# A change to a kernel

A Trainium2 kernel in Tile for eight cores. Each change is traced through the code before it is run; then its result is given, and at the end why.

## The inputs

From the reference program:

~~~python
kernel_name = 'mk_seq_postln_d1_jaxref_r8_d09752'
~~~

The reference program's inputs, by name, type and shape, before any split over the cores:

~~~text
L0_attn_x: bfloat16 [16, 256, 128]
L0_attn_w_q: bfloat16 [128, 128]
L0_attn_w_k: bfloat16 [128, 32]
L0_attn_w_v: bfloat16 [128, 32]
L0_attn_w_o: bfloat16 [128, 128]
L0_ffn_ln1_g: bfloat16 [128]
L0_ffn_ln1_b: bfloat16 [128]
L0_ffn_ln2_g: bfloat16 [128]
L0_ffn_ln2_b: bfloat16 [128]
L0_ffn_wq: bfloat16 [128, 128]
L0_ffn_bq: bfloat16 [128]
L0_ffn_wk: bfloat16 [128, 128]
L0_ffn_bk: bfloat16 [128]
L0_ffn_wv: bfloat16 [128, 128]
L0_ffn_bv: bfloat16 [128]
L0_ffn_wo: bfloat16 [128, 128]
L0_ffn_bo: bfloat16 [128]
L0_ffn_gate_w: bfloat16 [128, 8]
L0_ffn_gate_b: bfloat16 [8]
L0_ffn_w1: bfloat16 [8, 128, 512]
L0_ffn_b1: bfloat16 [8, 512]
L0_ffn_w2: bfloat16 [8, 512, 128]
L0_ffn_b2: bfloat16 [8, 128]
~~~

## The kernel

This version passes the check below.

~~~python
import numpy as np
import ml_dtypes
from concourse import mybir
from concourse.libnrt import PhysicalAddress, logical_to_physical_core_id
from concourse.replica_groups import get_dma_mask_from_physical
F32 = mybir.dt.float32
F16 = mybir.dt.float16
BF16 = mybir.dt.bfloat16
U32 = mybir.dt.uint32
AF = mybir.ActivationFunctionType
ALU = mybir.AluOpType
EPS = 1e-5
CAP = 50.0
SHIFT = 45.0
RS8 = 1.0 / np.sqrt(8.0)
def input_shard_spec():
    return {"L0_attn_x": (("core_a", "core_b", "hbm"), None, None)}
def _consts():
    p = np.arange(128)
    ident = np.eye(128)
    blk = (p[:, None] // 8 == p[None, :] // 8) / 8.0
    tri = (p[:, None] <= p[None, :]) * 1.0
    inv = 1.0 / 10000.0 ** (np.arange(0, 8, 2) / 8.0)
    pos = np.arange(256)
    d = p % 8
    ang = pos[None, :] * inv[d % 4][:, None]
    cos = np.cos(ang)
    sin = np.sin(ang) * np.where(d < 4, -1.0, 1.0)[:, None]
    masks = (((p[:, None] % 32) // 8) == np.arange(4)[None, :]) * 1.0
    c16 = np.concatenate([cos, sin, blk, ident], axis=1).astype(np.float16)
    cb = np.concatenate([ident, tri], axis=1).astype(ml_dtypes.bfloat16)
    c32 = masks.astype(np.float32)
    return c16, cb, c32
def kernel(tc, ins, outs):
    nc = tc.nc
    out = outs[0]
    g = {k[len("L0_"):]: v for k, v in ins.items()}
    c16_np, cb_np, c32_np = _consts()
    c16_d = nc.inline_tensor(c16_np, name="c16_table")
    cb_d = nc.inline_tensor(cb_np, name="cb_table")
    c32_d = nc.inline_tensor(c32_np, name="c32_table")
    from contextlib import ExitStack
    with ExitStack() as st:
        cp = st.enter_context(tc.sbuf_pool(name="cp", bufs=1))
        wp = st.enter_context(tc.sbuf_pool(name="wp", bufs=2))
        ps = st.enter_context(tc.psum_pool(name="ps", bufs=1))
        nc.scalar.preload_act_table_set("natural_log_exp_and_others")
        x_tok = cp.tile([128, 4, 128], BF16, name="x_tok")
        xin = g["attn_x"][:, :, :].rearrange("b (q p) d -> p (b q) d", p=128)
        nc.sync.dma_start(out=x_tok[:, 0:2, :], in_=xin[:, 0:2, :])
        cb = cp.tile([128, 256], BF16, name="cb")
        nc.scalar.dma_start(out=cb[:], in_=cb_d[:, :])
        wqkv = cp.tile([128, 192], BF16, name="wqkv")
        nc.sync.dma_start(out=wqkv[:, 128:160], in_=g["attn_w_k"][:, :])
        nc.scalar.dma_start(out=wqkv[:, 0:128], in_=g["attn_w_q"][:, :])
        nc.sync.dma_start(out=x_tok[:, 2:4, :], in_=xin[:, 2:4, :])
        c16 = cp.tile([128, 768], F16, name="c16")
        nc.scalar.dma_start(out=c16[:], in_=c16_d[:, :])
        c32 = cp.tile([128, 4], F32, name="c32")
        nc.sync.dma_start(out=c32[:], in_=c32_d[:, :])
        nc.sync.dma_start(out=wqkv[:, 160:192], in_=g["attn_w_v"][:, :])
        rows = cp.tile([8, 128], BF16, name="rows")
        for i, n in enumerate(("ln1_g", "ln1_b", "ln2_g", "ln2_b", "bq", "bk", "bv", "bo")):
            nc.gpsimd.dma_start(out=rows[i:i + 1, :], in_=g["ffn_" + n][:].unsqueeze(0))
        wo = cp.tile([128, 128], BF16, name="wo")
        nc.sync.dma_start(out=wo[:], in_=g["attn_w_o"][:, :])
        fqkv = cp.tile([128, 3, 128], BF16, name="fqkv")
        for i, n in enumerate(("wk", "wq", "wv")):
            nc.sync.dma_start(out=fqkv[:, i, :], in_=g["ffn_" + n][:, :])
        fwo = cp.tile([128, 128], BF16, name="fwo")
        nc.sync.dma_start(out=fwo[:], in_=g["ffn_wo"][:, :])
        gw = cp.tile([128, 8], BF16, name="gw")
        nc.sync.dma_start(out=gw[:], in_=g["ffn_gate_w"][:, :])
        bo_b = cp.tile([128, 128], BF16, name="bo_b")
        nc.sync.dma_start(out=bo_b[:], in_=g["ffn_bo"][:].partition_broadcast(128))
        gb_b = cp.tile([128, 8], BF16, name="gb_b")
        nc.sync.dma_start(out=gb_b[:], in_=g["ffn_gate_b"][:].partition_broadcast(128))
        b1r = cp.tile([128, 512], BF16, name="b1r")
        nc.gpsimd.memset(b1r[:], 0.0)
        b2r = cp.tile([128, 128], BF16, name="b2r")
        nc.gpsimd.memset(b2r[:], 0.0)
        nc.sync.dma_start(out=b1r[0:8, :], in_=g["ffn_b1"][:, :])
        nc.sync.dma_start(out=b2r[0:8, :], in_=g["ffn_b2"][:, :])
        w1 = cp.tile([128, 8, 512], BF16, name="w1")
        nc.sync.dma_start(out=w1[:], in_=g["ffn_w1"][:, :, :].rearrange("e h f -> h e f"))
        w2 = cp.tile([128, 4, 8, 128], BF16, name="w2")
        for c in range(4):
            nc.sync.dma_start(out=w2[:, c], in_=g["ffn_w2"][:, c * 128:(c + 1) * 128, :].rearrange("e p h -> p e h"))
        cosT = c16[:, 0:256]
        sinT = c16[:, 256:512]
        blk = c16[:, 512:640]
        idf = c16[:, 640:768]
        idb = cb[:, 0:128]
        trib = cb[:, 128:256]
        mask = [c32[:, j:j + 1] for j in range(4)]
        every = cp.tile([128, 8, 512], BF16, name="every")
        nc.vector.memset(every[:], 0.0)
        iota = cp.tile([128, 8], U32, name="iota")
        nc.gpsimd.iota(iota[:], pattern=[[1, 8]], base=0, channel_multiplier=0)
        mhalf = cp.tile([128, 3], F32, name="mhalf")
        nc.gpsimd.memset(mhalf[:, 0:2], -0.5)
        nc.gpsimd.memset(mhalf[:, 2:3], 0.5)
        ones = cp.tile([128, 128], F16, name="ones")
        nc.gpsimd.memset(ones[:], 1.0 / 128.0)
        va1 = cp.tile([128, 4, 4, 9], F16, name="va1")
        nc.gpsimd.memset(va1[:, :, :, 8:9], 1.0)
        va2 = [cp.tile([128, 2, 16, 9], F16, name=f"va2_{b}") for b in range(2)]
        for b in range(2):
            nc.gpsimd.memset(va2[b][:, :, :, 8:9], 1.0)
        ohp = [cp.tile([128, 128], F16, name=f"ohp{u}") for u in range(4)]
        for u in range(4):
            nc.gpsimd.memset(ohp[u][:], 0.0)
        bM = cp.tile([128, 8, 128], BF16, name="bM")
        nc.gpsimd.memset(bM[:], 0.0)
        wv_ = cp.tile([128, 3, 128], BF16, name="wv_")
        qv = wqkv[:, 0:128].rearrange("p (h s d) -> p h s d", s=2, d=4)
        qs = wv_[:, 0, :].rearrange("p (h s d) -> p h s d", s=2, d=4)
        kv = wqkv[:, 128:160].rearrange("p (h d) -> p h d", d=8)
        nc.vector.tensor_copy(out=qs[:, :, 0, :], in_=qv[:, :, 1, :])
        nc.vector.tensor_copy(out=qs[:, :, 1, :], in_=qv[:, :, 0, :])
        nc.vector.tensor_copy(out=wv_[:, 1, :].rearrange("p (h r d) -> p h r d", r=4, d=8), in_=kv.unsqueeze(2).to_broadcast([128, 4, 4, 8]))
        kr = wv_[:, 1, :].rearrange("p (h s d) -> p h s d", s=2, d=4)
        ks = wv_[:, 2, :].rearrange("p (h s d) -> p h s d", s=2, d=4)
        nc.vector.tensor_copy(out=ks[:, :, 0, :], in_=kr[:, :, 1, :])
        nc.vector.tensor_copy(out=ks[:, :, 1, :], in_=kr[:, :, 0, :])
        Mb = ps.tile([128, 512], F32, name="Mb", tag="M", bufs=1)
        def misc(name, dt=F32, shape=(128, 256), g=0):
            n = int(np.prod(shape[1:]))
            o = 256 * (g % 2)
            if dt == F32:
                ap = Mb[:, o:o + n]
            else:
                ap = Mb[:, o:o + n // 2].bitcast(dt)
            return ap if len(shape) == 2 else ap.rearrange("p (a c) -> p a c", a=shape[1])
        def moe(name, dt=F32, shape=(128, 512), t="A"):
            return ps.tile(list(shape), dt, name=name, tag="m" + t, bufs=1)
        def Stile(name):
            return ps.tile([128, 2, 512], F32, name=name, tag="S", bufs=2)
        Ob = ps.tile([128, 512], F32, name="Ob", tag="O", bufs=1)
        Oh = [Ob[:, 144 * i:144 * i + 144].rearrange("p (h d) -> p h d", d=9) for i in range(2)]
        rec_all = cp.tile([128, 8, 16], F32, name="rec_all")
        mine = cp.tile([128, 4, 128], BF16, name="mine")
        xn = [cp.tile([128, 128], F32, name=f"xn{u}") for u in range(4)]
        xr = [cp.tile([128, 128], F32, name=f"xr{u}") for u in range(4)]
        q2T = [cp.tile([128, 256], F16, name=f"q2T{b}") for b in range(2)]
        k2M = [cp.tile([128, 4, 256], F16, name=f"k2M{b}") for b in range(2)]
        xrG = [cp.tile([128, 8], F32, name=f"xrG{u}") for u in range(4)]
        qk1 = [cp.tile([128, 2, 256], F16, name=f"qk1_{b}") for b in range(2)]
        k1M = [cp.tile([128, 4, 256], F16, name=f"k1M_{b}") for b in range(2)]
        xT = cp.tile([128, 512], BF16, name="xT")
        st2 = ExitStack()
        st2.enter_context(tc.manual_schedule())
        pps, sqs, lnvs, m1s = [None] * 2, [None] * 2, [None] * 2, [None] * 2
        for b in range(2):
            xs = xT[:, b * 256:(b + 1) * 256]
            xt_ps = moe("xt_ps", BF16, (128, 256), "AB"[b])
            for t in range(2):
                nc.tensor.transpose(xt_ps[:, t * 128:(t + 1) * 128], x_tok[:, 2 * b + t, :], idb)
            nc.vector.tensor_copy(out=xs, in_=xt_ps[:])
        for b in range(2):
            xs = xT[:, b * 256:(b + 1) * 256]
            pp = pps[b] = Stile("pp")
            for k, w in enumerate((wqkv[:, 0:128], wv_[:, 1, :])):
                nc.tensor.matmul(pp[:, k, 0:256], lhsT=w, rhs=xs, start=True, stop=True)
            for k, w in enumerate((wv_[:, 0, :], wv_[:, 2, :])):
                nc.tensor.matmul(pp[:, k, 256:512], lhsT=w, rhs=xs, start=True, stop=True)
            sq = sqs[b] = wp.tile([128, 2, 256], F16, name="sq")
            nc.scalar.activation(sq[:], pp[:, :, 0:256], AF.Square)
            ms = moe("ms", t="AB"[b])
            nc.tensor.matmul(ms[:], lhsT=blk, rhs=sq[:].rearrange("p a s -> p (a s)"), start=True, stop=True)
            lnv = lnvs[b] = wp.tile([128, 512], F32, name="lnv")
            nc.scalar.activation(lnv[:], ms[:], AF.Ln, bias=EPS)
        def rope_a(b):
            pp = pps[b]
            m1 = m1s[b] = wp.tile([128, 2, 256], F16, name="m1")
            m2 = wp.tile([128, 2, 256], F16, name="m2")
            nc.vector.tensor_tensor(out=m1[:], in0=pp[:, :, 0:256], in1=cosT.unsqueeze(1).to_broadcast([128, 2, 256]), op=ALU.mult)
            nc.vector.tensor_tensor(out=m2[:], in0=pp[:, :, 256:512], in1=sinT.unsqueeze(1).to_broadcast([128, 2, 256]), op=ALU.mult)
            nc.vector.tensor_tensor(out=m1[:], in0=m1[:], in1=m2[:], op=ALU.add)
        def rope_b(b):
            xs = xT[:, b * 256:(b + 1) * 256]
            rs = wp.tile([128, 2, 256], F16, name="rs")
            nc.scalar.activation(rs[:].rearrange("p a s -> p (a s)"), lnvs[b][:], AF.Exp, scale=-0.5)
            nc.vector.tensor_tensor(out=qk1[b][:], in0=m1s[b][:], in1=rs[:], op=ALU.mult)
            for j in range(4):
                nc.vector.tensor_scalar(out=k1M[b][:, j, :], in0=qk1[b][:, 1, :], scalar1=mask[j], scalar2=None, op0=ALU.mult)
            v_ps = misc("v_ps", F32, (128, 2, 32), b)
            for t in range(2):
                nc.tensor.matmul(v_ps[:, t, :], lhsT=xs[:, t * 128:(t + 1) * 128], rhs=wqkv[:, 160:192], start=True, stop=True)
            nc.vector.tensor_copy(out=va1[:, 2 * b:2 * b + 2, :, 0:8], in_=v_ps.rearrange("p t (h d) -> p t h d", d=8))
        rope_a(0)
        rope_b(0)
        class Tile:
            def __init__(self, layer, b, qb, pi, jp, slot, last):
                self.layer, self.b, self.qb, self.pi, self.jp, self.slot, self.last = layer, b, qb, pi, jp, slot, last
                self.nj = 4 if layer == 1 and qb == 0 else 2
                self.nk = 1 if layer == 1 and qb == 0 else 2
            def scores(self):
                self.S = Stile("S")
                kM = k1M[self.b] if self.layer == 1 else k2M[self.b]
                qT = qk1[self.b][:, 0, :] if self.layer == 1 else q2T[self.b]
                q0 = self.qb * 128
                for jj in range(self.nj):
                    for kb in range(self.nk):
                        for ii in range(2):
                            i = 2 * self.pi + ii
                            r = slice(32 * i, 32 * i + 32)
                            c = (jj * self.nk + kb) * 128
                            nc.tensor.matmul(self.S[:, ii, c:c + 128], lhsT=kM[r, self.jp * self.nj + jj, kb * 128:kb * 128 + 128],
                                             rhs=qT[r, q0:q0 + 128], start=True, stop=True)
            def act_a(self):
                if self.layer == 1:
                    self.T = wp.tile([128, 2, 512], F16, name="T", bufs=3)
                    nc.scalar.activation(self.T[:], self.S[:], AF.Tanh, scale=float(RS8 / CAP))
                else:
                    self.P = wp.tile([128, 2, 512], BF16, name="P", bufs=4)
                    nc.scalar.activation(self.P[:], self.S[:], AF.Exp, scale=float(RS8), bias=-SHIFT)
            def act_b(self):
                self.P = wp.tile([128, 2, 512], BF16, name="P", bufs=4)
                nc.scalar.activation(self.P[:], self.T[:], AF.Exp, scale=CAP)
            def mask(self):
                pd = self.P[:].rearrange("p i (a k c) -> p i a k c", k=self.nk, c=128)[:, :, :, self.nk - 1, :]
                nc.vector.tensor_tensor(out=pd, in0=pd, in1=trib.unsqueeze(1).unsqueeze(1).to_broadcast([128, 2, self.nj, 128]), op=ALU.mult)
            def pv(self):
                O = Oh[self.slot % 2]
                for ii in range(2):
                    i = 2 * self.pi + ii
                    for jj in range(self.nj):
                        h = 4 * i + self.jp * self.nj + jj
                        for kb in range(self.nk):
                            c = (jj * self.nk + kb) * 128
                            v = va1[:, 2 * self.b + kb, i, :] if self.layer == 1 else va2[self.b][:, kb, h, :]
                            nc.tensor.matmul(O[:, h, :], lhsT=self.P[:, ii, c:c + 128], rhs=v, start=(kb == 0), stop=(kb == self.nk - 1))
                if self.last:
                    rec = rec_all[:, self.slot, :].unsqueeze(2)
                    nc.vector.reciprocal(out=rec, in_=O[:, :, 8:9])
                    on = ons[self.slot] = wp.tile([128, 16, 8], F16, name="on")
                    nc.vector.tensor_tensor(out=on[:], in0=O[:, :, 0:8], in1=rec.to_broadcast([128, 16, 8]), op=ALU.mult)
        ons = [None] * 8
        tiles = []
        for layer in (1, 2):
            for b in range(2):
                for qb in range(2):
                    jps = 1 if layer == 1 and qb == 0 else 2
                    for jp in range(jps):
                        for pi in range(2):
                            tiles.append(Tile(layer, b, qb, pi, jp, (layer - 1) * 4 + 2 * b + qb, jp == jps - 1 and pi == 1))
        def proj_out(slot, w, act, res):
            n = w.shape[1]
            ot_ps = misc("ot_ps", F16, (128, 128), slot)
            nc.tensor.transpose(ot_ps, ons[slot][:].rearrange("p h d -> p (h d)"), idf)
            oT = wp.tile([128, 128], F16, name="oT")
            if act:
                nc.scalar.copy(oT[:], ot_ps)
            else:
                nc.vector.tensor_copy(out=oT[:], in_=ot_ps)
            yield
            y = misc("y", F32, (128, n), slot)
            nc.tensor.matmul(y, lhsT=oT[:], rhs=w, start=True, stop=True)
            res.append(y)
        def ln_stats(x, both):
            bs = wp.tile([128, 6], F32, name="bs")
            mv = wp.tile([128, 2], F32, name="mv")
            nc.vector.bn_stats(out=bs[:], in_=x)
            nc.vector.bn_aggr(out=mv[:], in_=bs[:])
            pw = wp.tile([128, 3], F32, name="pw")
            rr = wp.tile([128, 3], F32, name="rr")
            n = 3 if both else 1
            nc.vector.tensor_scalar(out=pw[:, 0:1], in0=mv[:, 1:2], scalar1=EPS, scalar2=None, op0=ALU.add)
            if both:
                nc.vector.tensor_scalar(out=pw[:, 1:3], in0=mv[:, 1:2].to_broadcast([128, 2]), scalar1=1.0 + EPS, scalar2=EPS * EPS, op0=ALU.mult, op1=ALU.add)
            nc.gpsimd.tensor_tensor(out=rr[:, 0:n], in0=pw[:, 0:n], in1=mhalf[:, 0:n], op=ALU.pow)
            return mv, rr
        def normed(eng, dst, x, mv, rr, k):
            eng.tensor_scalar(out=dst, in0=x, scalar1=mv[:, 0:1], scalar2=rr[:, k:k + 1], op0=ALU.subtract, op1=ALU.mult)
        def mid(u):
            b, qb = u // 2, u % 2
            cs = slice(qb * 128, qb * 128 + 128)
            res = []
            yield from proj_out(u, wo[:], False, res)
            y = res[0]
            x1 = wp.tile([128, 128], F32, name="x1")
            nc.vector.tensor_tensor(out=x1[:], in0=y, in1=x_tok[:, u, :], op=ALU.add)
            mv, rr = ln_stats(x1[:], True)
            yield
            z1 = wp.tile([128, 128], F16, name="z1")
            normed(nc.vector, z1[:], x1[:], mv, rr, 1)
            qr = wp.tile([128, 1], F32, name="qr")
            nc.gpsimd.tensor_tensor(out=qr[:], in0=rr[:, 0:1], in1=rr[:, 2:3], op=ALU.mult)
            normed(nc.gpsimd, xn[u][:], x1[:], mv, rr, 0)
            nc.gpsimd.tensor_tensor(out=xr[u][:], in0=xn[u][:], in1=crow[:], op=ALU.add)
            yield
            zt = misc("zt", F16, (128, 128), u)
            nc.tensor.transpose(zt, z1[:], idf)
            zT = wp.tile([128, 128], F16, name="zT")
            nc.vector.tensor_copy(out=zT[:], in_=zt)
            yield
            qk = misc("qk", F32, (128, 2, 128), u)
            nc.tensor.matmul(qk[:, 0, :], lhsT=fwn[:, 0:128], rhs=zT[:], start=True, stop=True)
            nc.tensor.matmul(qk[:, 1, :], lhsT=fwn[:, 128:256], rhs=zT[:], start=True, stop=True)
            k2T = wp.tile([128, 128], F16, name="k2T")
            nc.vector.tensor_scalar(out=k2T[:], in0=qk[:, 0, :], scalar1=bias2[:, 0:1], scalar2=None, op0=ALU.add)
            nc.vector.tensor_scalar(out=q2T[b][:, cs], in0=qk[:, 1, :], scalar1=bias2[:, 1:2], scalar2=None, op0=ALU.add)
            for j in range(4):
                nc.vector.tensor_scalar(out=k2M[b][:, j, cs], in0=k2T[:], scalar1=mask[j], scalar2=None, op0=ALU.mult)
            yield
            vv = misc("vv", F32, (128, 136), u)
            nc.tensor.matmul(vv, lhsT=zT[:], rhs=fwn[:, 256:392], start=True, stop=True)
            nc.vector.tensor_copy(out=va2[b][:, qb, :, 0:8], in_=vv[:, 0:128].rearrange("p (h d) -> p h d", d=8))
            nc.vector.scalar_tensor_tensor(out=xrG[u][:], in0=vv[:, 128:136], scalar=qr[:], in1=crG[:], op0=ALU.mult, op1=ALU.add)
            yield
        stt_ = {}
        def tailA(u, act):
            res = []
            yield from proj_out(4 + u, woG[:], act, res)
            y = res[0]
            x2 = wp.tile([128, 128], F32, name="x2")
            nc.vector.tensor_tensor(out=x2[:], in0=y[:, 0:128], in1=xr[u][:], op=ALU.add)
            mv, rr = ln_stats(x2[:], False)
            lr = wp.tile([128, 8], F32, name="lr")
            nc.vector.tensor_tensor(out=lr[:], in0=y[:, 128:136], in1=xrG[u][:], op=ALU.add)
            yield
            lg = wp.tile([128, 8], F32, name="lg")
            nc.vector.scalar_tensor_tensor(out=lg[:], in0=lr[:], scalar=rr[:, 0:1], in1=gbp[:], op0=ALU.mult, op1=ALU.add)
            z2 = wp.tile([128, 128], F16, name="z2")
            normed(nc.vector if act else nc.gpsimd, z2[:], x2[:], mv, rr, 0)
            nc.gpsimd.tensor_tensor(out=xn[u][:], in0=xn[u][:], in1=x2[:], op=ALU.add)
            mx = wp.tile([128, 8], F32, name="mx")
            ix = wp.tile([128, 8], U32, name="ix")
            oh = wp.tile([128, 8], F32, name="oh", bufs=3)
            ohx = wp.tile([128, 8, 2], F16, name="ohx")
            nc.vector.max(out=mx[:], in_=lg[:])
            nc.vector.max_index(out=ix[:], in_max=mx[:], in_values=lg[:])
            nc.vector.tensor_tensor(out=ohx[:], in0=iota[:].unsqueeze(2).to_broadcast([128, 8, 2]),
                                    in1=ix[:, 0:1].unsqueeze(2).to_broadcast([128, 8, 2]), op=ALU.is_equal)
            nc.gpsimd.tensor_copy(out=ohp[u][:, 0:8], in_=ohx[:, :, 0])
            nc.gpsimd.tensor_copy(out=oh[:], in_=ohx[:, :, 0])
            D = wp.tile([128, 8, 128], F16, name="D")
            hTe = wp.tile([128, 8, 128], F16, name="hTe", bufs=3)
            ohT = wp.tile([128, 128], F16, name="ohT", bufs=3)
            def mkD(hf):
                es = slice(4 * hf, 4 * hf + 4)
                nc.vector.tensor_tensor(out=D[:, es, :].rearrange("p e (t w) -> p e t w", w=2),
                                        in0=idf.rearrange("p (t w) -> p t w", w=2).unsqueeze(1).to_broadcast([128, 4, 64, 2]),
                                        in1=ohx[:, es, :].unsqueeze(2).to_broadcast([128, 4, 64, 2]), op=ALU.mult)
            mkD(0)
            yield
            for hf in range(2):
                At = moe("At")
                nc.tensor.matmul(At[:], lhsT=z2[:], rhs=D[:, 4 * hf:4 * hf + 4, :].rearrange("p e t -> p (e t)"), start=True, stop=True)
                if hf == 0:
                    mkD(1)
                    ohT_ps = misc("ohT_ps", F16, (128, 128), u)
                    nc.tensor.transpose(ohT_ps, ohp[u][:], idf)
                dst = hTe[:, 4 * hf:4 * hf + 4, :].rearrange("p e t -> p (e t)")
                if act and hf == 0:
                    nc.scalar.activation(dst, At[:], AF.Copy, scale=ln2g)
                else:
                    nc.vector.tensor_scalar(out=dst, in0=At[:], scalar1=ln2g, scalar2=None, op0=ALU.mult)
                if hf == 0:
                    if act:
                        nc.scalar.copy(ohT[:], ohT_ps)
                    else:
                        nc.vector.tensor_copy(out=ohT[:], in_=ohT_ps)
                    stt_[u] = (hTe, ohT, oh)
                yield
        def tailB(u, act):
            hTe, ohT, oh = stt_[u]
            zz = moe("zz", F32, (128, 4, 128), "B")
            md = wp.tile([128, 4, 128], BF16, name="md")
            def w2mm(t, hf, c):
                nc.tensor.matmul(t[:, :, :].rearrange("p e h -> p (e h)"), lhsT=md[:, c, :],
                                 rhs=w2[:, c, 4 * hf:4 * hf + 4, :].rearrange("p e h -> p (e h)"), start=(c == 0), stop=(c == 3))
            for c in range(4):
                cc = slice(c * 128, c * 128 + 128)
                nc.tensor.matmul(zz[:, c, :], lhsT=b1p[:, cc], rhs=ohT[:], start=True, stop=False)
                for e in range(8):
                    nc.tensor.matmul(zz[:, c, :], lhsT=w1[:, e, cc], rhs=hTe[:, e, :], start=False, stop=(e == 7))
                if act:
                    nc.scalar.activation(md[:, c, :], zz[:, c, :], AF.Relu)
                elif c % 2 == 1:
                    nc.vector.tensor_scalar(out=md[:, c - 1:c + 1, :], in0=zz[:, c - 1:c + 1, :], scalar1=0.0, scalar2=None, op0=ALU.max)
                yield
            bb = Ob[:, 288:416]
            nc.tensor.matmul(bb, lhsT=ohT[:], rhs=b2r[:], start=True, stop=True)
            bx = wp.tile([128, 128], F32, name="bx")
            nc.vector.tensor_tensor(out=bx[:], in0=bb, in1=xn[u][:], op=ALU.add)
            if act:
                yy = Stile("yy")
                ye, ye2 = yy[:, 0, :].rearrange("p (e h) -> p e h", h=128), yy[:, 1, :].rearrange("p (e h) -> p e h", h=128)
            else:
                ye = moe("ye", F32, (128, 4, 128), "B")
            w2mm(ye, 0, 0)
            w2mm(ye, 0, 1)
            yield
            w2mm(ye, 0, 2)
            w2mm(ye, 0, 3)
            acc = [wp.tile([128, 128], F32, name=f"acc{i}") for i in range(4)]
            src = [bx, None]
            k = 0
            def sel(t, e4, e):
                nonlocal k
                w = k % 2
                d = acc[k % 4]
                if src[w] is None:
                    nc.vector.tensor_scalar(out=d[:], in0=t[:, e4, :], scalar1=oh[:, e:e + 1], scalar2=None, op0=ALU.mult)
                else:
                    nc.vector.scalar_tensor_tensor(out=d[:], in0=t[:, e4, :], scalar=oh[:, e:e + 1], in1=src[w][:], op0=ALU.mult, op1=ALU.add)
                src[w] = d
                k += 1
            if not act:
                for c in range(4):
                    sel(ye, c, c)
                ye2 = moe("ye", F32, (128, 4, 128), "B")
                yield
                w2mm(ye2, 1, 0)
                w2mm(ye2, 1, 1)
                yield
                w2mm(ye2, 1, 2)
                w2mm(ye2, 1, 3)
            else:
                for c in range(4):
                    w2mm(ye2, 1, c)
                    sel(ye, c, c)
            for c in range(4):
                sel(ye2, c, 4 + c)
            yield
            fin = wp.tile([128, 128], F32, name="fin")
            nc.gpsimd.tensor_tensor(out=fin[:], in0=src[0][:], in1=src[1][:], op=ALU.add) if not act else \
                nc.vector.tensor_tensor(out=fin[:], in0=src[0][:], in1=src[1][:], op=ALU.add)
            mv, rr = ln_stats(fin[:], False)
            yield
            normed(nc.vector if act else nc.gpsimd, mine[:, u, :], fin[:], mv, rr, 0)
            yield
        def params():
            nonlocal ln1g, ln2g, fwn, bias2, woG, crow, crG, gbp, b1p, colb
            cols = cp.tile([128, 8], F32, name="cols")
            colb = cp.tile([128, 8], BF16, name="colb")
            cr_ps = moe("cr_ps", BF16, (128, 8))
            nc.tensor.transpose(cr_ps[:], rows[:], cb[0:8, 0:8])
            nc.vector.tensor_copy(out=cols[:], in_=cr_ps[:])
            nc.gpsimd.tensor_copy(out=colb[:], in_=cols[:])
            yield
            ln1g, ln2g = cols[:, 0:1], cols[:, 2:3]
            fwn = cp.tile([128, 392], F16, name="fwn")
            nc.gpsimd.tensor_scalar(out=fwn[:, 0:384], in0=fqkv[:].rearrange("p a d -> p (a d)"), scalar1=ln1g, scalar2=None, op0=ALU.mult)
            bias2 = cp.tile([128, 3], F32, name="bias2")
            bi_ps = moe("bi_ps", F32, (128, 3))
            for i in range(3):
                nc.tensor.matmul(bi_ps[:, i:i + 1], lhsT=fqkv[:, i, :], rhs=colb[:, 1:2], start=True, stop=True)
            nc.vector.tensor_tensor(out=bias2[:, 0:1], in0=bi_ps[:, 0:1], in1=cols[:, 5:6], op=ALU.add)
            nc.vector.tensor_tensor(out=bias2[:, 1:2], in0=bi_ps[:, 1:2], in1=cols[:, 4:5], op=ALU.add)
            nc.vector.tensor_tensor(out=bias2[:, 2:3], in0=bi_ps[:, 2:3], in1=cols[:, 6:7], op=ALU.add)
            bvb = cp.tile([128, 1], F16, name="bvb")
            nc.gpsimd.tensor_copy(out=bvb[:], in_=bias2[:, 2:3])
            yield
            G = cp.tile([128, 8], F32, name="G")
            Gh = cp.tile([128, 8], F16, name="Gh")
            nc.gpsimd.tensor_scalar(out=G[:], in0=gw[:], scalar1=ln2g, scalar2=None, op0=ALU.mult)
            nc.gpsimd.tensor_copy(out=Gh[:], in_=G[:])
            gm_ps = moe("gm_ps", F32, (128, 8))
            nc.tensor.matmul(gm_ps[:], lhsT=ones[:], rhs=Gh[:], start=True, stop=True)
            nc.vector.tensor_tensor(out=fwn[:, 384:392], in0=G[:], in1=gm_ps[:], op=ALU.subtract)
            Gc = fwn[:, 384:392]
            yield
            wot_ps = moe("wot_ps", BF16, (128, 128))
            nc.tensor.transpose(wot_ps[:], fwo[:], idb)
            woT = cp.tile([128, 128], BF16, name="woT")
            nc.vector.tensor_copy(out=woT[:], in_=wot_ps[:])
            woG = cp.tile([128, 136], F16, name="woG")
            nc.gpsimd.tensor_copy(out=woG[:, 0:128], in_=fwo[:])
            yield
            wg_ps = moe("wg_ps", F32, (128, 8))
            nc.tensor.matmul(wg_ps[:], lhsT=woT[:], rhs=Gc, start=True, stop=True)
            nc.vector.tensor_copy(out=woG[:, 128:136], in_=wg_ps[:])
            c_ps = moe("c_ps", F32, (128, 128))
            nc.tensor.matmul(c_ps[:], lhsT=bvb[:].to_broadcast([128, 128]), rhs=fwo[:], start=True, stop=True)
            crow = cp.tile([128, 128], F32, name="crow")
            nc.vector.tensor_tensor(out=crow[:], in0=c_ps[:], in1=bo_b[:], op=ALU.add)
            yield
            cc_ps = moe("cc_ps", F32, (128, 1))
            nc.tensor.matmul(cc_ps[:], lhsT=fwo[:], rhs=bvb[:], start=True, stop=True)
            ccol = cp.tile([128, 1], F16, name="ccol")
            nc.vector.tensor_tensor(out=ccol[:], in0=cc_ps[:], in1=cols[:, 7:8], op=ALU.add)
            yield
            gb_ps = moe("gb_ps", F32, (128, 2, 8))
            nc.tensor.matmul(gb_ps[:, 0, :], lhsT=ccol[:].to_broadcast([128, 128]), rhs=Gc, start=True, stop=True)
            nc.tensor.matmul(gb_ps[:, 1, :], lhsT=colb[:, 3:4].to_broadcast([128, 128]), rhs=gw[:], start=True, stop=True)
            crG = cp.tile([128, 8], F32, name="crG")
            nc.vector.tensor_copy(out=crG[:], in_=gb_ps[:, 0, :])
            gbp = cp.tile([128, 8], F32, name="gbp")
            nc.vector.tensor_tensor(out=gbp[:], in0=gb_ps[:, 1, :], in1=gb_b[:], op=ALU.add)
            yield
            bMd = bM[:].rearrange("p a b -> p (a b)")[:, 0:1024:129]
            nc.gpsimd.tensor_copy(out=bMd, in_=colb[:, 3:4].to_broadcast([128, 8]))
            b1p = cp.tile([128, 512], F16, name="b1p")
            yield
        def bias1():
            b1_ps = moe("b1_ps", t="B")
            for e in range(8):
                nc.tensor.matmul(b1_ps[:], lhsT=bM[:, e, :], rhs=w1[:, e, :], start=(e == 0), stop=False)
                yield
            nc.tensor.matmul(b1_ps[:], lhsT=idb, rhs=b1r[:], start=False, stop=True)
            nc.vector.tensor_copy(out=b1p[:], in_=b1_ps[:])
            yield
        def proj1c_g(b):
            rope_b(b)
            yield
        ln1g = ln2g = fwn = bias2 = woG = crow = crG = gbp = b1p = colb = None
        def chain(*gens):
            for x in gens:
                yield from x
        def run(gen, n):
            for _ in range(n):
                if next(gen, 0) == 0:
                    pass
        M = [mid(u) for u in range(4)]
        A = [tailA(u, u == 3) for u in range(4)]
        B = [tailB(u, u >= 2) for u in range(4)]
        P0 = params()
        P1 = proj1c_g(1)
        B1 = bias1()
        plan = {
            0: [(P1, 1), (P0, 1)], 1: [(P0, 2)], 2: [(P0, 2)], 3: [(P0, 9)],
            4: [(M[0], 2), (B1, 1)], 5: [(M[0], 2), (B1, 1)], 6: [(M[0], 9), (B1, 1)], 7: [(B1, 2)],
            8: [(M[1], 2), (B1, 2)], 9: [(M[1], 2), (B1, 1)], 10: [(M[1], 9), (M[2], 1), (B1, 9)], 11: [(M[2], 2)],
            12: [(M[2], 1)], 13: [(M[2], 9)], 14: [(M[3], 2)], 15: [(M[3], 1)], 16: [(M[3], 1)], 17: [(M[3], 1), (A[0], 1)],
            18: [(M[3], 9), (A[0], 1)], 19: [(A[0], 1)], 20: [(A[0], 1)], 21: [(A[0], 9), (A[1], 1)], 22: [(B[0], 1), (A[1], 1)],
            23: [(B[0], 1), (A[1], 1)], 24: [(B[0], 1), (A[1], 1)], 25: [(B[0], 1), (A[1], 9), (A[2], 1)], 26: [(B[0], 1), (A[2], 1)],
            27: [(B[0], 1), (A[2], 1)],
            28: [(A[2], 1), (B[0], 1)], 29: [(A[3], 1), (A[2], 9), (B[0], 1)],
        }
        N = len(tiles)
        tiles[0].scores()
        rope_a(1)
        for k in range(N + 2):
            if k < N:
                tiles[k].act_a()
            prev1 = 0 <= k - 1 < N and tiles[k - 1].layer == 1
            if prev1:
                tiles[k - 1].act_b()
            if k + 1 < N:
                tiles[k + 1].scores()
            for gen, n in plan.get(k, []):
                run(gen, n)
            if 0 <= k - 2 < N and tiles[k - 2].layer == 1:
                tiles[k - 2].pv()
            if 0 <= k - 1 < N and tiles[k - 1].layer == 2:
                tiles[k - 1].pv()
            if prev1:
                tiles[k - 1].mask()
        for spec in ([(A[3], 1), (B[0], 1), (B[1], 1)], [(B[0], 9), (B[1], 1)], [(A[3], 1), (B[1], 2)], [(A[3], 1), (B[1], 2)],
                     [(A[3], 1), (B[1], 1)], [(A[3], 9), (B[1], 1), (B[2], 1)], [(B[1], 9), (B[2], 1)], [(B[2], 2)], [(B[3], 1)],
                     [(B[2], 1), (B[3], 1)], [(B[2], 1), (B[3], 1)], [(B[2], 9), (B[3], 99)]):
            for gen, n in spec:
                run(gen, n)
        st2.close()
        with tc.collective(replica_groups=[list(range(8))], shared_outs=[every[:]], sems=1) as cc:
            for arm in tc.SwitchCoreId([mybir.EngineType.Pool]):
                base = arm.logical - arm.logical % 8
                r = arm.logical % 8
                def phys(k):
                    return logical_to_physical_core_id(base + k, arm.node_id_4)
                if r:
                    pa = PhysicalAddress.from_phys(phys(0), node_id=arm.node_id_4)
                    cc.remote_dma(every[:, r, :], mine[:].rearrange("p t d -> p (t d)"), remote_sem=cc.sems[0],
                                  pid=pa.pnc, routing_id=pa.rid, dma_engine_mask=get_dma_mask_from_physical(int(arm.pa.phys), phys(0)))
                else:
                    cc.wait_entry_barrier(synchronizes=[every[:]])
                    n = sum(bin(get_dma_mask_from_physical(phys(k), phys(0))).count("1") for k in range(1, 8))
                    cc.wait_inc(cc.sems[0], n, acquire=[every[:]])
        nc.sync.dma_start(out=out[0:2, :, :].rearrange("b (q p) d -> p b q d", p=128), in_=mine[:].rearrange("p (b q) d -> p b q d", q=2))
        ov = out[2:16, :, :].rearrange("(r b) (q p) d -> p r b q d", r=7, p=128)
        nc.sync.dma_start(out=ov, in_=every[:, 1:8, :].rearrange("p r (b q d) -> p r b q d", b=2, q=2))
~~~

## The check

Each version is built for the chip and then run in the instruction-level simulator with its race detector on. The run must end, and the outputs must be finite and agree with the reference within bounds. A version can fail by a data race, a semaphore race, a deadlock, NaN or inf, wrong values, a read of memory that it has not written, or a refusal by the build. The simulator fills memory that was never written with NaN and refuses most reads of bytes that still belong to an earlier tile. Tile gives a tile its slot at its first write; tiles of one tag take their slots in the order in which the code first writes them, while other ready work may be reordered; a deadlock over slots is found when the kernel is built.

## Change 1, to the kernel above

~~~diff
--- before.py
+++ after.py
@@ -1,5 +1,4 @@
 import numpy as np
-import ml_dtypes
 from concourse import mybir
 from concourse.libnrt import PhysicalAddress, logical_to_physical_core_id
 from concourse.replica_groups import get_dma_mask_from_physical
@@ -19,7 +18,6 @@
     p = np.arange(128)
     ident = np.eye(128)
     blk = (p[:, None] // 8 == p[None, :] // 8) / 8.0
-    tri = (p[:, None] <= p[None, :]) * 1.0
     inv = 1.0 / 10000.0 ** (np.arange(0, 8, 2) / 8.0)
     pos = np.arange(256)
     d = p % 8
@@ -28,37 +26,38 @@
     sin = np.sin(ang) * np.where(d < 4, -1.0, 1.0)[:, None]
     masks = (((p[:, None] % 32) // 8) == np.arange(4)[None, :]) * 1.0
     c16 = np.concatenate([cos, sin, blk, ident], axis=1).astype(np.float16)
-    cb = np.concatenate([ident, tri], axis=1).astype(ml_dtypes.bfloat16)
     c32 = masks.astype(np.float32)
-    return c16, cb, c32
+    return c16, c32
 def kernel(tc, ins, outs):
     nc = tc.nc
     out = outs[0]
     g = {k[len("L0_"):]: v for k, v in ins.items()}
-    c16_np, cb_np, c32_np = _consts()
+    c16_np, c32_np = _consts()
     c16_d = nc.inline_tensor(c16_np, name="c16_table")
-    cb_d = nc.inline_tensor(cb_np, name="cb_table")
     c32_d = nc.inline_tensor(c32_np, name="c32_table")
     from contextlib import ExitStack
     with ExitStack() as st:
         cp = st.enter_context(tc.sbuf_pool(name="cp", bufs=1))
         wp = st.enter_context(tc.sbuf_pool(name="wp", bufs=2))
         ps = st.enter_context(tc.psum_pool(name="ps", bufs=1))
-        nc.scalar.preload_act_table_set("natural_log_exp_and_others")
         x_tok = cp.tile([128, 4, 128], BF16, name="x_tok")
         xin = g["attn_x"][:, :, :].rearrange("b (q p) d -> p (b q) d", p=128)
         nc.sync.dma_start(out=x_tok[:, 0:2, :], in_=xin[:, 0:2, :])
-        cb = cp.tile([128, 256], BF16, name="cb")
-        nc.scalar.dma_start(out=cb[:], in_=cb_d[:, :])
         wqkv = cp.tile([128, 192], BF16, name="wqkv")
+        nc.scalar.dma_start(out=wqkv[:, 0:128], in_=g["attn_w_q"][:, :])
         nc.sync.dma_start(out=wqkv[:, 128:160], in_=g["attn_w_k"][:, :])
-        nc.scalar.dma_start(out=wqkv[:, 0:128], in_=g["attn_w_q"][:, :])
-        nc.sync.dma_start(out=x_tok[:, 2:4, :], in_=xin[:, 2:4, :])
+        nc.scalar.dma_start(out=x_tok[:, 2:4, :], in_=xin[:, 2:4, :])
+        nc.scalar.preload_act_table_set("natural_log_exp_and_others")
         c16 = cp.tile([128, 768], F16, name="c16")
-        nc.scalar.dma_start(out=c16[:], in_=c16_d[:, :])
+        nc.sync.dma_start(out=c16[:], in_=c16_d[:, :])
         c32 = cp.tile([128, 4], F32, name="c32")
         nc.sync.dma_start(out=c32[:], in_=c32_d[:, :])
         nc.sync.dma_start(out=wqkv[:, 160:192], in_=g["attn_w_v"][:, :])
+        cb = cp.tile([128, 256], BF16, name="cb")
+        wsrc = cp.tile([128, 128], BF16, name="wsrc")
+        nc.vector.memset(wsrc[:], 0.0)
+        nc.gpsimd.memset(cb[:, 0:128], 0.0)
+        nc.gpsimd.affine_select(out=cb[:, 0:128], in_=cb[:, 0:128], pattern=[[-1, 128]], compare_op=ALU.not_equal, fill=1.0, base=0, channel_multiplier=1)
         rows = cp.tile([8, 128], BF16, name="rows")
         for i, n in enumerate(("ln1_g", "ln1_b", "ln2_g", "ln2_b", "bq", "bk", "bv", "bo")):
             nc.gpsimd.dma_start(out=rows[i:i + 1, :], in_=g["ffn_" + n][:].unsqueeze(0))
@@ -86,6 +85,8 @@
         w2 = cp.tile([128, 4, 8, 128], BF16, name="w2")
         for c in range(4):
             nc.sync.dma_start(out=w2[:, c], in_=g["ffn_w2"][:, c * 128:(c + 1) * 128, :].rearrange("e p h -> p e h"))
+        nc.gpsimd.memset(cb[:, 128:256], 1.0)
+        nc.gpsimd.affine_select(out=cb[:, 128:256], in_=cb[:, 128:256], pattern=[[1, 128]], compare_op=ALU.is_ge, fill=0.0, base=0, channel_multiplier=-1)
         cosT = c16[:, 0:256]
         sinT = c16[:, 256:512]
         blk = c16[:, 512:640]
@@ -94,7 +95,6 @@
         trib = cb[:, 128:256]
         mask = [c32[:, j:j + 1] for j in range(4)]
         every = cp.tile([128, 8, 512], BF16, name="every")
-        nc.vector.memset(every[:], 0.0)
         iota = cp.tile([128, 8], U32, name="iota")
         nc.gpsimd.iota(iota[:], pattern=[[1, 8]], base=0, channel_multiplier=0)
         mhalf = cp.tile([128, 3], F32, name="mhalf")
@@ -112,17 +112,19 @@
             nc.gpsimd.memset(ohp[u][:], 0.0)
         bM = cp.tile([128, 8, 128], BF16, name="bM")
         nc.gpsimd.memset(bM[:], 0.0)
+        nc.gpsimd.memset(every[:], 0.0)
         wv_ = cp.tile([128, 3, 128], BF16, name="wv_")
         qv = wqkv[:, 0:128].rearrange("p (h s d) -> p h s d", s=2, d=4)
         qs = wv_[:, 0, :].rearrange("p (h s d) -> p h s d", s=2, d=4)
         kv = wqkv[:, 128:160].rearrange("p (h d) -> p h d", d=8)
-        nc.vector.tensor_copy(out=qs[:, :, 0, :], in_=qv[:, :, 1, :])
-        nc.vector.tensor_copy(out=qs[:, :, 1, :], in_=qv[:, :, 0, :])
-        nc.vector.tensor_copy(out=wv_[:, 1, :].rearrange("p (h r d) -> p h r d", r=4, d=8), in_=kv.unsqueeze(2).to_broadcast([128, 4, 4, 8]))
         kr = wv_[:, 1, :].rearrange("p (h s d) -> p h s d", s=2, d=4)
         ks = wv_[:, 2, :].rearrange("p (h s d) -> p h s d", s=2, d=4)
-        nc.vector.tensor_copy(out=ks[:, :, 0, :], in_=kr[:, :, 1, :])
-        nc.vector.tensor_copy(out=ks[:, :, 1, :], in_=kr[:, :, 0, :])
+        def swaps():
+            nc.vector.tensor_copy(out=wv_[:, 1, :].rearrange("p (h r d) -> p h r d", r=4, d=8), in_=kv.unsqueeze(2).to_broadcast([128, 4, 4, 8]))
+            nc.vector.tensor_copy(out=qs[:, :, 0, :], in_=qv[:, :, 1, :])
+            nc.vector.tensor_copy(out=qs[:, :, 1, :], in_=qv[:, :, 0, :])
+            nc.vector.tensor_copy(out=ks[:, :, 0, :], in_=kr[:, :, 1, :])
+            nc.vector.tensor_copy(out=ks[:, :, 1, :], in_=kr[:, :, 0, :])
         Mb = ps.tile([128, 512], F32, name="Mb", tag="M", bufs=1)
         def misc(name, dt=F32, shape=(128, 256), g=0):
             n = int(np.prod(shape[1:]))
@@ -148,47 +150,58 @@
         qk1 = [cp.tile([128, 2, 256], F16, name=f"qk1_{b}") for b in range(2)]
         k1M = [cp.tile([128, 4, 256], F16, name=f"k1M_{b}") for b in range(2)]
         xT = cp.tile([128, 512], BF16, name="xT")
+        def warm(n):
+            for _ in range(n):
+                nc.tensor.matmul(Ob[:, 416:512], lhsT=wsrc[:], rhs=wsrc[:, 0:96], start=True, stop=True)
         st2 = ExitStack()
         st2.enter_context(tc.manual_schedule())
         pps, sqs, lnvs, m1s = [None] * 2, [None] * 2, [None] * 2, [None] * 2
+        warm(24)
         for b in range(2):
             xs = xT[:, b * 256:(b + 1) * 256]
             xt_ps = moe("xt_ps", BF16, (128, 256), "AB"[b])
             for t in range(2):
                 nc.tensor.transpose(xt_ps[:, t * 128:(t + 1) * 128], x_tok[:, 2 * b + t, :], idb)
             nc.vector.tensor_copy(out=xs, in_=xt_ps[:])
+        swaps()
         for b in range(2):
             xs = xT[:, b * 256:(b + 1) * 256]
             pp = pps[b] = Stile("pp")
             for k, w in enumerate((wqkv[:, 0:128], wv_[:, 1, :])):
-                nc.tensor.matmul(pp[:, k, 0:256], lhsT=w, rhs=xs, start=True, stop=True)
-            for k, w in enumerate((wv_[:, 0, :], wv_[:, 2, :])):
-                nc.tensor.matmul(pp[:, k, 256:512], lhsT=w, rhs=xs, start=True, stop=True)
-            sq = sqs[b] = wp.tile([128, 2, 256], F16, name="sq")
-            nc.scalar.activation(sq[:], pp[:, :, 0:256], AF.Square)
+                nc.tensor.matmul(pp[:, 0, k * 256:k * 256 + 256], lhsT=w, rhs=xs, start=True, stop=True)
+            sq = sqs[b] = wp.tile([128, 512], F16, name="sq")
+            nc.scalar.activation(sq[:], pp[:, 0, :], AF.Square)
+        for k, w in enumerate((wv_[:, 0, :], wv_[:, 2, :])):
+            nc.tensor.matmul(pps[0][:, 1, k * 256:k * 256 + 256], lhsT=w, rhs=xT[:, 0:256], start=True, stop=True)
+        for b in range(2):
             ms = moe("ms", t="AB"[b])
-            nc.tensor.matmul(ms[:], lhsT=blk, rhs=sq[:].rearrange("p a s -> p (a s)"), start=True, stop=True)
+            nc.tensor.matmul(ms[:], lhsT=blk, rhs=sqs[b][:], start=True, stop=True)
             lnv = lnvs[b] = wp.tile([128, 512], F32, name="lnv")
             nc.scalar.activation(lnv[:], ms[:], AF.Ln, bias=EPS)
+        for k, w in enumerate((wv_[:, 0, :], wv_[:, 2, :])):
+            nc.tensor.matmul(pps[1][:, 1, k * 256:k * 256 + 256], lhsT=w, rhs=xT[:, 256:512], start=True, stop=True)
+        def rope_m(b, k):
+            tab = (cosT, sinT)[k]
+            if k == 1:
+                m1s[b] = [wp.tile([128, 2, 256], F16, name=f"m{i}") for i in range(2)]
+            nc.vector.tensor_tensor(out=m1s[b][k][:], in0=pps[b][:, k, :].rearrange("p (a s) -> p a s", a=2), in1=tab.unsqueeze(1).to_broadcast([128, 2, 256]), op=ALU.mult)
         def rope_a(b):
-            pp = pps[b]
-            m1 = m1s[b] = wp.tile([128, 2, 256], F16, name="m1")
-            m2 = wp.tile([128, 2, 256], F16, name="m2")
-            nc.vector.tensor_tensor(out=m1[:], in0=pp[:, :, 0:256], in1=cosT.unsqueeze(1).to_broadcast([128, 2, 256]), op=ALU.mult)
-            nc.vector.tensor_tensor(out=m2[:], in0=pp[:, :, 256:512], in1=sinT.unsqueeze(1).to_broadcast([128, 2, 256]), op=ALU.mult)
-            nc.vector.tensor_tensor(out=m1[:], in0=m1[:], in1=m2[:], op=ALU.add)
+            nc.vector.tensor_tensor(out=m1s[b][0][:], in0=m1s[b][0][:], in1=m1s[b][1][:], op=ALU.add)
         def rope_b(b):
             xs = xT[:, b * 256:(b + 1) * 256]
             rs = wp.tile([128, 2, 256], F16, name="rs")
             nc.scalar.activation(rs[:].rearrange("p a s -> p (a s)"), lnvs[b][:], AF.Exp, scale=-0.5)
-            nc.vector.tensor_tensor(out=qk1[b][:], in0=m1s[b][:], in1=rs[:], op=ALU.mult)
+            nc.vector.tensor_tensor(out=qk1[b][:], in0=m1s[b][0][:], in1=rs[:], op=ALU.mult)
             for j in range(4):
                 nc.vector.tensor_scalar(out=k1M[b][:, j, :], in0=qk1[b][:, 1, :], scalar1=mask[j], scalar2=None, op0=ALU.mult)
             v_ps = misc("v_ps", F32, (128, 2, 32), b)
             for t in range(2):
                 nc.tensor.matmul(v_ps[:, t, :], lhsT=xs[:, t * 128:(t + 1) * 128], rhs=wqkv[:, 160:192], start=True, stop=True)
             nc.vector.tensor_copy(out=va1[:, 2 * b:2 * b + 2, :, 0:8], in_=v_ps.rearrange("p t (h d) -> p t h d", d=8))
+        rope_m(0, 1)
+        rope_m(0, 0)
         rope_a(0)
+        rope_m(1, 1)
         rope_b(0)
         class Tile:
             def __init__(self, layer, b, qb, pi, jp, slot, last):
@@ -366,7 +379,11 @@
                 yield
         def tailB(u, act):
             hTe, ohT, oh = stt_[u]
-            zz = moe("zz", F32, (128, 4, 128), "B")
+            if u == 2:
+                zs = Stile("zs")
+                zz = zs[:, 0, :].rearrange("p (c t) -> p c t", t=128)
+            else:
+                zz = moe("zz", F32, (128, 4, 128), "B")
             md = wp.tile([128, 4, 128], BF16, name="md")
             def w2mm(t, hf, c):
                 nc.tensor.matmul(t[:, :, :].rearrange("p e h -> p (e h)"), lhsT=md[:, c, :],
@@ -532,6 +549,7 @@
         }
         N = len(tiles)
         tiles[0].scores()
+        rope_m(1, 0)
         rope_a(1)
         for k in range(N + 2):
             if k < N:
@@ -543,17 +561,19 @@
                 tiles[k + 1].scores()
             for gen, n in plan.get(k, []):
                 run(gen, n)
+            warm(10 if k < 12 else 4)
             if 0 <= k - 2 < N and tiles[k - 2].layer == 1:
                 tiles[k - 2].pv()
             if 0 <= k - 1 < N and tiles[k - 1].layer == 2:
                 tiles[k - 1].pv()
             if prev1:
                 tiles[k - 1].mask()
-        for spec in ([(A[3], 1), (B[0], 1), (B[1], 1)], [(B[0], 9), (B[1], 1)], [(A[3], 1), (B[1], 2)], [(A[3], 1), (B[1], 2)],
-                     [(A[3], 1), (B[1], 1)], [(A[3], 9), (B[1], 1), (B[2], 1)], [(B[1], 9), (B[2], 1)], [(B[2], 2)], [(B[3], 1)],
-                     [(B[2], 1), (B[3], 1)], [(B[2], 1), (B[3], 1)], [(B[2], 9), (B[3], 99)]):
+        for spec in ([(A[3], 1), (B[0], 1), (B[1], 1)], [(B[0], 9), (B[1], 1)], [(A[3], 1), (B[1], 1)], [(B[1], 1)], [(A[3], 1), (B[1], 1)],
+                     [(B[1], 1)], [(A[3], 1), (B[1], 1), (B[2], 1)], [(A[3], 9), (B[1], 1), (B[2], 1)], [(B[1], 9), (B[2], 1)], [(B[2], 1)],
+                     [(B[3], 1), (B[2], 1)], [(B[3], 1), (B[2], 1)], [(B[3], 1), (B[2], 1)], [(B[3], 1), (B[2], 9)], [(B[3], 99)]):
             for gen, n in spec:
                 run(gen, n)
+            warm(3)
         st2.close()
         with tc.collective(replica_groups=[list(range(8))], shared_outs=[every[:]], sems=1) as cc:
             for arm in tc.SwitchCoreId([mybir.EngineType.Pool]):
~~~

### Trace

1. Hunks in order.
 - Host tables: `tri`, the `cb` table and `ml_dtypes` go.
 - Loads: the second half of `x_tok` moves to the scalar queue, `c16` to sync, and the table preload goes after the scalar DMAs.
 - `cb` is built on Pool by `memset` and `affine_select`; new tile `wsrc`, 256 bytes a partition.
 - The memset of `every` moves from vector to Pool.
 - The weight swaps become `swaps()`, called after the `xt_ps` copies.
 - `warm(n)` adds matmuls into `Ob[:, 416:512]`.
 - `pp` is laid out by plain/swapped instead of by q/k; `sq` becomes [128, 512]; `rope_a` is split into `rope_m` and `rope_a`.
 - `tailB(2)` takes `zz` from tag "S" instead of "mB".
 - The tail `spec` list is new, with `warm(3)` after each entry and `warm(10 or 4)` in the main loop.

2. Does the Pool-built `cb` equal the old table? For the first half the selector is p − i, from `channel_multiplier=1` and step −1. `not_equal` keeps the 0.0 off the diagonal and fills 1.0 where p = i, an identity. For the second half it is i − p; `is_ge` keeps 1.0 for p ≤ i and fills 0.0 elsewhere, which is `p[:, None] <= p[None, :]`. Both halves are written by memset before the select reads them. `idb`, `trib` and `cb[0:8, 0:8]` name the same ranges. The operands are SBUF, legal for Pool. No other use of `ml_dtypes` or `cb_d` remains.

3. Who writes the moved operands before the first read? `wsrc` is memset on vector before `warm(24)`. `xt_ps` needs `x_tok` and `idb`. `swaps()` writes `wv_[:, 1]` first, then `qs`, then `ks` from `kr`, which is that same `wv_[:, 1]`. The first matmul with `w = wv_[:, 1, :]` comes after the call in program order, and so do those with `wv_[:, 0]` and `wv_[:, 2]`. All writers precede their readers, so Tile has the edges.

4. Is the `pp` arithmetic unchanged? `pp[:, 0, 0:256]` is q and `pp[:, 0, 256:512]` is k; `pp[:, 1, :]` holds swapped q and swapped k. `sq` from `pp[:, 0, :]` is q² then k², the old flattening of `[128, 2, 256]`. `rope_m(b, 0)` multiplies the plain bank by `cosT`, and `rope_m(b, 1)` the swapped bank by `sinT`; viewed as (a, s), a = 0 is q and a = 1 is k. `rope_b` multiplies by `rs` in the same order. Two `start=True` matmuls share a bank, but each is a whole group, so clearing bits harms no partial sum. Each multiply has one PSUM input.

5. Is `m1s[b]` defined before `m1s[b][0]` is used? For b = 0 the order is `rope_m(0, 1)`, which makes both tiles, `rope_m(0, 0)`, `rope_a(0)`, `rope_b(0)`. For b = 1 it is `rope_m(1, 1)`, later `rope_m(1, 0)`, `rope_a(1)`, and `rope_b(1)` only through `P1` at k = 0. Tags m0 and m1 have two slots each for two tiles.

6. Can the S tag lock at the start? First writes go pp0, pp1, S0, S1. S0 takes pp0's slot; its last reader `rope_m(0, 0)` is issued before `tiles[0].scores()`. S1 is written at k = 0 and needs pp1's last reader, `rope_m(1, 0)`, issued before the loop. In "mA"/"mB" the order is xt, xt, ms, ms, each xt being copied out earlier. `sqs` holds two live tiles in two slots. PE's order pp0, pp1, pps[0] bank 1, ms0, ms1, pps[1] bank 1 waits only on the loads and on earlier vector and ACT work. No cycle.

7. Does `warm` spoil accumulation in Ob's bank? The Trainium skill's PSUM page says a first matmul clears the written bits of the whole 2 KiB bank over the quadrants it writes, here all four. Heads occupy columns 0–287 and `bb` 288–415; `warm` writes 416–511, exactly 96 columns. The question is whether any group in Ob is open when `warm` runs. In `pv` the kb = 0 and kb = 1 matmuls of one head are adjacent, and `warm` is called only at the start and between `pv`, generator steps and specs. `bb` is one matmul. Only bits are cleared, so finished heads of a slot spread over several tiles keep their data. Groups open across yields (`zz`, `ye`, `b1_ps`) are in other banks.

8. Can `warm` collide with vector reads of Ob? `reciprocal` and the `on` multiply read the bank, as does `bx`. Ob is one tile, and Tile serialises same-bank accesses of two engines within a tensor. PE then waits for vector instructions earlier in program order, and those wait on earlier work still. Columns 416–511 are never read.

9. Run the new tail. After k = 29, B0 has done 8 steps, A3 one, and A2 is finished. Spec 1: A3 step 2, B0 step 9, B1 step 1 with `zz` in mB after B0's last `sel`. B1 takes one step each from spec 2, reaching `ye2` readers at step 8 in spec 8 and finishing in spec 9. A3 steps 3, 4, 5 fall in specs 3, 5, 7. B2 step 1 is in spec 7, and `stt_[2]` was set at k = 29 at the latest. B3 step 1 is in spec 11, after A3 wrote both halves of `hTe`.

10. Slots in the tail. S order: S26, S27, zs, yy(2), yy(3). zs takes S26's slot and yy(2) S27's, both already consumed. yy(3), first written in spec 15, can take zs's slot, last read by the `Relu` of c = 3 in spec 10. mB: `zz` of B3 follows B1's `ye2`, read out in spec 8. `md` has two slots: B2's needs B0 done, B3's (spec 11) needs B1's last `w2mm` (spec 8). `oh` has three: A3's in spec 3 needs B0's sels, already issued. `rr`/`mv`: A3's and B0's coexist in two slots, both spent by spec 3; B1's come in spec 9. `acc` and `bx` of B3 need B1 finished, true by spec 9. All steps are spent by `(B[3], 99)`.

11. Does `zs` serve `zz`? `zs[:, 0, :]` viewed (c t) is [128, 4, 128]; u = 2 has `act` true, so only `zz[:, c, :]` is used. The other bank of zs is neither written nor read. Each c group closes at e = 7 before the next begins; ACT reading against PE writing in that bank is within one tensor. PSUM stays at M 1, A 1, B 1, S 4, O 1: eight banks.

12. Could the Pool memset of `every` meet a remote write? `shared_outs=[every[:]]` and `wait_entry_barrier(synchronizes=[every[:]])` name the buffer, whichever engine clears it. Whether the ready signal waits for a Pool write just as for a vector one is inside the collective, which is not printed; Tile tracks the write by access, and the memset precedes the collective in the code. The GPSIMD page warns that consecutive Pool instructions are no barrier between cores, so this rests on Tile's semaphore. No printed line shows the order lost.

13. Weighing: values, slots, banks and first writes all hold. The riskiest new access is `warm`'s `start=True` write into the bank of live attention sums, closed by the adjacent kb pair in `pv` and by Ob being one tile. The remaining doubt is the Pool memset before the collective. The forecast is a pass.

Verdict before the run: it passes the check (chance of passing: 85 in 100).

### Result

The version passed the check.

## Why change 1 passed

A near version deadlocked:

~~~text
concourse.bass_interp.DeadlockException: Deadlock detected!
Tile zz_1617 (needed by I-1619, InstMatmult from kernel.py::389) is waiting for a slot of tag 'mB' of pool 'ps' (bufs=1); all of that tag's slots are held by ye_1608.
If the tiles on a line above must be live at the same time, raise bufs= for their tag or give some of them another tag.
Core 0, ins I-1620, InstMatmult from kernel.py::391 deadlocked waiting for instruction I-1619, InstMatmult from kernel.py::389 to start in instruction I-1620
Core 0, ins I-1621, InstMatmult from kernel.py::391 deadlocked waiting for instruction I-1620, InstMatmult from kernel.py::391 to start in instruction I-1621
[cut]
~~~

From that version to this one:

~~~diff
--- before.py
+++ after.py
@@ -380,5 +380,9 @@
         def tailB(u, act):
             hTe, ohT, oh = stt_[u]
-            zz = moe("zz", F32, (128, 4, 128), "A" if u == 3 else "B")
+            if u == 2:
+                zs = Stile("zs")
+                zz = zs[:, 0, :].rearrange("p (c t) -> p c t", t=128)
+            else:
+                zz = moe("zz", F32, (128, 4, 128), "B")
             md = wp.tile([128, 4, 128], BF16, name="md")
             def w2mm(t, hf, c):
~~~

The riskiest place is where `tailB(2)` starts beside `tailB(1)`. Tag "mB" has one slot (`bufs=1` in `moe`). The seventh tail entry runs B1's step 7, which writes `ye2` by `w2mm(ye2, 1, 0)` and `w2mm(ye2, 1, 1)`, and then B2's step 1, which first writes `zz`. B1's `w2mm(ye2, 1, 2)`, `w2mm(ye2, 1, 3)` and the `sel` reads that free `ye2` come in the eighth entry.

The near version had `"A" if u == 3 else "B"`, so B2's `zz` needed mB. That matches the message: zz_1617 waits for a slot of 'mB' held by ye_1608, and the next matmuls wait behind I-1619. The message gives no `u`, but only B2 against B1's `ye2` fits: B0's `zz` comes before any `ye`, B0's `ye2` is read out before B1 starts, and B3 used "A". The code is inside `tc.manual_schedule()`, which keeps TensorE's instructions in the order written, so the freeing matmuls could not pass the blocked one.

Here `zs = Stile("zs")` takes a slot of the two-slot tag "S" whose earlier user, S26, is consumed. B3's `zz` returns to mB in the eleventh entry, after `ye2` was read out. The rule, one slot per live tile, comes from the message and `bufs=1`. In the kernel printed first, `(B[1], 1), (B[2], 1)` in the sixth tail entry put B1's step 8 before B2's first; in the new list the same pair in the seventh entry puts only B1's step 7 before it.

On a chip. No chip run of this version is shown, and a pass in the simulator leaves that open.

The trace in hindsight. The forecast was right. Steps 9 to 11 carried it: B2's first step in the seventh entry, `ye2`'s readers in the eighth, and `zs` on tag S. The three facts were never joined into the reason for `zs`, and step 13 named `warm` as the riskiest access.

Step 7 is false in "Groups open across yields (`zz`, `ye`, `b1_ps`)": each `zz` group closes at `stop=(e == 7)` before the `yield`, as step 11 says; `ye` and `b1_ps` do span yields. The conclusion stands.

Step 12 rested on the collective's unprinted inside; the run reported no race there, in the simulator only.

To carry over. When a new interleaving starts one generator before another has finished with a `bufs=1` PSUM tag, list that tag's first writes and last reads step by step, and check that no first write precedes, on TensorE, the matmuls that lead to the holder's release.
